# A change to a kernel

A Trainium2 kernel in Tile. Each change is traced through the code before it is run; then its result is given, and at the end why.

## The inputs

The reference program's inputs, by name, type and shape:

~~~text
x: float32 [8, 512, 2048]
ctx_4096: float32 [8, 512, 2048]
mask_Bx1x4096_ff1: float32 [8, 1, 2048]
g_xattn: float32 [1]
g_ffn: float32 [1]
L0_xattn_Wq: float32 [256, 512]
L0_xattn_bq: float32 [256]
L0_xattn_Wk: float32 [256, 512]
L0_xattn_bk: float32 [256]
L0_xattn_Wv: float32 [256, 512]
L0_xattn_bv: float32 [256]
L0_xattn_Wo: float32 [512, 256]
L0_xattn_bo: float32 [512]
L0_ffn_router_weight: float32 [64, 2048]
L0_ffn_router_bias: float32 [64]
L0_ffn_expert_bias: float32 [64, 2048]
~~~

## The kernel

This version passes the check below.

~~~python
import math
from contextlib import ExitStack
import concourse.bass as bass
import concourse.tile as tile
from concourse import mybir
from concourse.masks import make_identity
from concourse._compat import with_exitstack
F32 = mybir.dt.float32
BF16 = mybir.dt.bfloat16
AF = mybir.ActivationFunctionType
ALU = mybir.AluOpType
AX = mybir.AxisListType
PSUM = bass.MemoryType.PSUM
P = 128
EPS = 1e-5
NEG = -1e9
def bf16_terms(value, n):
    import ml_dtypes
    terms = []
    for _ in range(n):
        t = float(ml_dtypes.bfloat16(value))
        terms.append(t)
        value -= t
    assert value == 0.0
    return terms
@with_exitstack
def flamingo_gated_kernel(
    ctx: ExitStack,
    tc: tile.TileContext,
    x: bass.AP,
    c: bass.AP,
    masks: bass.AP,
    g_xattn: bass.AP,
    g_ffn: bass.AP,
    wqT: bass.AP,
    bq: bass.AP,
    wkT: bass.AP,
    bk: bass.AP,
    wvT: bass.AP,
    bv: bass.AP,
    woT: bass.AP,
    bo: bass.AP,
    rwT: bass.AP,
    rb: bass.AP,
    eb: bass.AP,
    out: bass.AP,
):
    nc = tc.nc
    B, D, S = x.shape
    DK = wqT.shape[1]
    E = eb.shape[0]
    H = 8
    DH = DK // H
    W = P
    NM = D // P
    NE = DK // P
    HR = P // DH
    CW = 512
    NCH = S // CW
    NPP = 2
    HW = NPP * W
    NH = CW // HW
    NK = S // P
    KC = CW // P
    NC = B * NCH
    NG = NC * NH
    SPB = NCH * NH
    SW = 512
    scale = 1.0 / math.sqrt(DH)
    const = ctx.enter_context(tc.tile_pool(name="const", bufs=1))
    work = ctx.enter_context(tc.tile_pool(name="work", bufs=2))
    small = ctx.enter_context(tc.tile_pool(name="small", bufs=2))
    ps_sc = ctx.enter_context(tc.tile_pool(name="ps_sc", bufs=1, space=PSUM))
    ps_tr = ctx.enter_context(tc.tile_pool(name="ps_tr", bufs=2, space=PSUM))
    ps_mm = ctx.enter_context(tc.tile_pool(name="ps_mm", bufs=2, space=PSUM))
    ctx.enter_context(tc.manual_schedule())
    def columns(ch):
        return slice((ch % NCH) * CW, (ch % NCH + 1) * CW)
    def rows_of(t, b, cs):
        return t[b, :, cs].rearrange("(m p) s -> p m s", p=P)
    raw, xn, cxs, mks, xr = {}, {}, {}, {}, {}
    def load_raw(b, i):
        m, j = i // (S // SW), i % (S // SW)
        t = work.tile([P, SW], F32, tag="raw", name=f"raw_{b}_{i}")
        nc.sync.dma_start(t, x[b, m * P : (m + 1) * P, j * SW : (j + 1) * SW])
        raw[b, i] = t
    def load_xn(ch):
        t = work.tile([P, NM, CW], F32, tag="xn", name=f"xn_{ch}")
        nc.sync.dma_start(t, rows_of(x, ch // NCH, columns(ch)))
        xn[ch] = t
    def load_cx(ch, h, queue=nc.sync):
        t = work.tile([P, NM, HW], F32, tag="cx", name=f"cx_{ch}_{h}")
        s0 = (ch % NCH) * CW + h * HW
        queue.dma_start(t, rows_of(c, ch // NCH, slice(s0, s0 + HW)))
        cxs[ch, h] = t
    def load_mask(ch):
        t = work.tile([P, CW], F32, tag="mk", name=f"mk_{ch}", bufs=4)
        nc.sync.dma_start(t, masks[ch // NCH, :, columns(ch)].to_broadcast([P, CW]))
        mks[ch] = t
    def load_xr(ch, queue=nc.sync):
        t = work.tile([P, NM, CW], F32, tag="xr", name=f"xr_{ch}", bufs=6)
        queue.dma_start(t, rows_of(x, ch // NCH, columns(ch)))
        xr[ch] = t
    wv_sb = const.tile([P, NM, DK], F32, name="wv_sb")
    wq_sb = const.tile([P, NM, DK], F32, name="wq_sb")
    wk_sb = const.tile([P, NM, DK], F32, name="wk_sb")
    wo_sb = const.tile([P, NE, D], F32, name="wo_sb")
    rw_sb = const.tile([P, NK, E], F32, name="rw_sb")
    eb_sb = const.tile([2 * E, S], F32, name="eb_sb")
    bv_sb = const.tile([P, DK], F32, name="bv_sb")
    rb_sb = const.tile([P, E], F32, name="rb_sb")
    bq_sb = const.tile([P, NE], F32, name="bq_sb")
    bk_sb = const.tile([P, NE], F32, name="bk_sb")
    bo_sb = const.tile([P, NM], F32, name="bo_sb")
    gates = const.tile([P, 2], F32, name="gates")
    nc.scalar.dma_start(bv_sb, bv.partition_broadcast(P))
    nc.sync.dma_start(wv_sb, wvT.rearrange("(m p) e -> p m e", p=P))
    load_cx(0, 0, nc.scalar)
    load_xr(0)
    load_xr(1, nc.scalar)
    load_cx(0, 1)
    load_xr(2)
    load_xr(3, nc.scalar)
    nc.sync.dma_start(wq_sb, wqT.rearrange("(m p) e -> p m e", p=P))
    nc.scalar.dma_start(wk_sb, wkT.rearrange("(m p) e -> p m e", p=P))
    load_mask(0)
    with nc.allow_non_contiguous_dma(reason="short bias vectors onto partitions"):
        nc.scalar.dma_start(bq_sb, bq.rearrange("(t p) -> p t", p=P))
        nc.scalar.dma_start(bk_sb, bk.rearrange("(t p) -> p t", p=P))
        nc.scalar.dma_start(bo_sb, bo.rearrange("(t p) -> p t", p=P))
    nc.scalar.dma_start(gates[:, 0:1], g_xattn.partition_broadcast(P))
    nc.scalar.dma_start(gates[:, 1:2], g_ffn.partition_broadcast(P))
    nc.scalar.dma_start(rb_sb, rb.partition_broadcast(P))
    def load_later_weights():
        nc.sync.dma_start(wo_sb, woT.rearrange("(t p) d -> p t d", p=P))
        nc.sync.dma_start(rw_sb, rwT.rearrange("(k p) e -> p k e", p=P))
        for i in range(2):
            nc.sync.dma_start(eb_sb[i * E : (i + 1) * E, :], eb)
    ident = const.tile([P, P], F32, name="ident")
    make_identity(nc, ident)
    ident2 = const.tile([P, E], F32, name="ident2")
    for i in range(2):
        nc.vector.tensor_copy(
            ident2[i * E : (i + 1) * E, :], ident[i * E : (i + 1) * E, i * E : (i + 1) * E]
        )
    ones = const.tile([P, P], F32, name="ones")
    nc.vector.memset(ones, 1.0)
    negw = const.tile([P, P], BF16, name="negw")
    nc.vector.memset(negw, 0.0)
    terms = bf16_terms(NEG, 3)
    for r in range(HR):
        for i in reversed(range(3)):
            nc.vector.memset(negw[r * DH : r * DH + i + 1, :], terms[i])
    d1, d2 = slice(0, NM // 2), slice(NM // 2, NM)
    ws = [const.tile([P, NM // 2, DK], F32, name=f"ws{i}") for i in (1, 2, 4)]
    ws1, ws2, ws4 = ws
    w11, w12, w21, w22 = wk_sb[:, d1, :], wk_sb[:, d2, :], wq_sb[:, d1, :], wq_sb[:, d2, :]
    def weight_sums():
        nc.gpsimd.tensor_tensor(ws1, w21, w22, ALU.add)
        nc.gpsimd.tensor_tensor(ws2, ws1, w11, ALU.subtract)
        nc.gpsimd.tensor_tensor(ws4, w12, ws2, ALU.subtract)
    def weight_sums_in_place():
        nc.vector.tensor_tensor(w21, w11, w21, ALU.subtract)
        nc.vector.tensor_scalar(w22, w22, -1.0, None, ALU.mult)
    half = const.tile([P, NM], F32, name="half")
    nc.vector.memset(half, -0.5)
    tgates = const.tile([P, 2], F32, name="tgates")
    rwsum = const.tile([P, E], F32, name="rwsum")
    def prepare():
        nc.scalar.activation(tgates, gates, AF.Tanh)
        nc.vector.tensor_scalar_mul(bo_sb, bo_sb, tgates[:, 0:1])
        nc.gpsimd.tensor_scalar_mul(wo_sb, wo_sb, tgates[:, 0:1])
        nc.gpsimd.tensor_scalar_mul(eb_sb, eb_sb, tgates[:, 1:2])
        pr = ps_tr.tile([P, E], F32, tag="tr", name="pr")
        for k in range(NK):
            nc.tensor.matmul(pr, ones, rw_sb[:, k, :], start=(k == 0), stop=(k == NK - 1))
        nc.scalar.copy(rwsum, pr)
    st1, ln1, st2, lns, nmrs = {}, {}, {}, {}, {}
    def aggregate(st, n, name):
        mv = small.tile([P, NM, 2], F32, tag="mv", name=f"mv{name}", bufs=4)
        for m in range(NM):
            nc.vector.bn_aggr(mv[:, m, :], st[:, m, :n, :])
        v = small.tile([P, NM], F32, tag="var", name=f"v{name}")
        nc.vector.tensor_scalar(v, mv[:, :, 1], EPS, None, ALU.add)
        r = small.tile([P, NM], F32, tag="rstd", name=f"rs{name}", bufs=4)
        nc.gpsimd.tensor_tensor(r, v, half, ALU.pow)
        lns[name] = mv, v, r
    def refine(name):
        mv, v, r = lns.pop(name)
        y = small.tile([P, NM], F32, tag="newton", name=f"y{name}")
        nc.vector.tensor_tensor(y, r, r, ALU.mult)
        nc.vector.tensor_tensor(y, y, v, ALU.mult)
        nc.vector.tensor_scalar(y, y, -0.5, 1.5, ALU.mult, ALU.add)
        nc.vector.tensor_tensor(r, r, y, ALU.mult)
        nmean = small.tile([P, NM], F32, tag="nmean", name=f"nmean{name}", bufs=4)
        nc.vector.tensor_scalar(nmean, mv[:, :, 0], -1.0, None, ALU.mult)
        return nmean, r
    def statistics(b, m, piece, x_):
        if b not in st1:
            st1[b] = small.tile([P, NM, S // 512, 6], F32, tag="st1", name=f"st1_{b}")
        nc.vector.bn_stats(st1[b][:, m, piece, :], x_)
    def stats_x(b, i):
        per = S // SW
        m, j = i // per, i % per
        t = raw.pop((b, i))
        for k in range(SW // 512):
            statistics(b, m, j * (SW // 512) + k, t[:, k * 512 : (k + 1) * 512])
    def norm(ch, engines=None):
        nmean, rs = ln1[ch // NCH]
        if ch // NCH not in nmrs:
            nmr = small.tile([P, NM], F32, tag="nmr", name=f"nmr_{ch}")
            nc.vector.tensor_tensor(nmr, nmean, rs, ALU.mult)
            nmrs[ch // NCH] = nmr
        source = xn.get(ch)
        if source is None:
            source = xr[ch]
            xn[ch] = work.tile([P, NM, CW], F32, tag="xn", name=f"xn_{ch}")
        for m in range(NM):
            e = engines[m] if engines else nc.scalar
            if e is nc.scalar:
                e.activation(
                    xn[ch][:, m, :], source[:, m, :], AF.Identity,
                    bias=nmrs[ch // NCH][:, m : m + 1], scale=rs[:, m : m + 1],
                )
                continue
            e.tensor_scalar(
                xn[ch][:, m, :], source[:, m, :], nmean[:, m : m + 1], rs[:, m : m + 1],
                ALU.add, ALU.mult,
            )
    xts = {}
    c1, c2 = slice(0, CW // 2), slice(CW // 2, CW)
    def sums_of_x(ch, k):
        b11, b12 = xn[ch][:, d1, c1], xn[ch][:, d1, c2]
        b21, b22 = xn[ch][:, d2, c1], xn[ch][:, d2, c2]
        if k == 0:
            xts[ch] = work.tile([P, 3, NM // 2, CW // 2], F32, tag="xt", name=f"xt_{ch}", bufs=1)
        t2, t3, t4 = (xts[ch][:, i, :, :] for i in range(3))
        if k == 0:
            nc.gpsimd.tensor_tensor(t3, b22, b12, ALU.subtract)
        elif k == 1:
            nc.gpsimd.tensor_tensor(t2, t3, b11, ALU.add)
        else:
            nc.gpsimd.tensor_tensor(b12, b12, b11, ALU.subtract)
            nc.gpsimd.tensor_tensor(t4, t2, b21, ALU.subtract)
    qss, kss, vTs, m01s, mnegs = {}, {}, {}, {}, {}
    def mask(ch):
        m01 = work.tile([P, CW], F32, tag="m01", name=f"m01_{ch}", bufs=1)
        nc.vector.tensor_scalar(m01, mks[ch], 0.0, scale, ALU.is_gt, ALU.mult)
        mneg = work.tile([P, CW], BF16, tag="mneg", name=f"mneg_{ch}")
        nc.vector.tensor_scalar(mneg, m01, 0.0, None, ALU.is_equal)
        m01s[ch], mnegs[ch] = m01, mneg
        qss[ch] = work.tile([P, NE, CW], F32, tag="qs", name=f"qs_{ch}")
        kss[ch] = work.tile([P, NE, CW], F32, tag="ks", name=f"ks_{ch}")
    late = []
    def product(shape, name, r=None):
        if late:
            late.append(late.pop(0))
            r = late[0]
        if r is not None:
            return ps_sc.tile(shape, F32, tag=f"sc{r}", name=name)
        return ps_mm.tile(shape, F32, tag="mm", name=name)
    def projected(w_sb, ch, e, name):
        pt = product([P, CW], f"{name}_{ch}_{e}")
        for m in range(NM):
            nc.tensor.matmul(
                pt, w_sb[:, m, e * P : (e + 1) * P], xn[ch][:, m, :],
                start=(m == 0), stop=(m == NM - 1),
            )
        return pt
    def queries(ch, e):
        pq = projected(wq_sb, ch, e, "pq")
        nc.vector.tensor_scalar(qss[ch][:, e, :], pq, bq_sb[:, e : e + 1], None, ALU.add)
    def keys(ch, e):
        pk = projected(wk_sb, ch, e, "pk")
        nc.vector.scalar_tensor_tensor(
            kss[ch][:, e, :], pk, bk_sb[:, e : e + 1], m01s[ch], ALU.add, ALU.mult
        )
    def queries_and_keys(ch, e, between):
        es = slice(e * P, (e + 1) * P)
        x_, t_ = xn[ch], xts[ch]
        q, k = qss[ch][:, e, :], kss[ch][:, e, :]
        bq_, bk_, m01 = bq_sb[:, e : e + 1], bk_sb[:, e : e + 1], m01s[ch]
        s1, s5, u2, u4 = (
            work.tile([P, CW // 2], F32, tag=t, name=f"{t}_{ch}_{e}", bufs=1)
            for t in ("s1", "s5", "u2", "u4")
        )
        banks = [product([P, 2, CW // 2], f"qk_{ch}_{e}_0")]
        def block(i, w_, xb):
            out_ = banks[i // 2][:, i % 2, :]
            for j in range(NM // 2):
                nc.tensor.matmul(
                    out_, w_[:, j, es], xb[:, j, :], start=(j == 0), stop=(j == NM // 2 - 1)
                )
            return out_
        p1 = block(0, w11, x_[:, d1, c1])
        p6 = block(1, ws2, t_[:, 0, :, :])
        nc.vector.tensor_copy(s1, p1)
        nc.vector.tensor_tensor(u2, p6, s1, ALU.add)
        banks.append(product([P, 2, CW // 2], f"qk_{ch}_{e}_1"))
        p2 = block(2, w12, x_[:, d2, c1])
        p5 = block(3, ws1, x_[:, d1, c2])
        nc.vector.scalar_tensor_tensor(k[:, c1], p2, bk_, s1, ALU.add, ALU.add)
        nc.vector.tensor_copy(s5, p5)
        nc.gpsimd.tensor_tensor(u4, u2, s5, ALU.add)
        between(0)
        banks.append(product([P, 2, CW // 2], f"qk_{ch}_{e}_2"))
        p7 = block(4, w21, t_[:, 1, :, :])
        p3 = block(5, ws4, x_[:, d2, c2])
        u3 = work.tile([P, CW // 2], F32, tag="s1", name=f"u3_{ch}_{e}", bufs=1)
        nc.vector.scalar_tensor_tensor(u3, p7, bq_, u2, ALU.add, ALU.add)
        nc.gpsimd.tensor_tensor(q[:, c2], u3, s5, ALU.add)
        nc.vector.scalar_tensor_tensor(k[:, c2], p3, bk_, u4, ALU.add, ALU.add)
        between(1)
        banks.append(product([P, 2, CW // 2], f"qk_{ch}_{e}_3"))
        p4 = block(6, w22, t_[:, 2, :, :])
        nc.vector.tensor_tensor(q[:, c1], p4, u3, ALU.add)
        nc.vector.tensor_tensor(k, k, m01, ALU.mult)
    pvs = {}
    def values(ch, h, i, r=None):
        if i == 0:
            pvs[ch, h] = product([P, NPP, DK], f"pv_{ch}_{h}", r)
        cx, pv = cxs[ch, h], pvs[ch, h]
        for m in range(NM):
            nc.tensor.matmul(
                pv[:, i, :], cx[:, m, i * W : (i + 1) * W], wv_sb[:, m, :],
                start=(m == 0), stop=(m == NM - 1),
            )
    def values_out(ch, h):
        pv = pvs.pop((ch, h))
        del cxs[ch, h]
        vT = work.tile([P, NPP, DK], F32, tag="vT", name=f"vT_{ch}_{h}", bufs=4)
        nc.vector.tensor_tensor(vT, pv, bv_sb[:, None, :].to_broadcast([P, NPP, DK]), ALU.add)
        vTs[ch, h] = vT
    pairs = {}
    def scores(g):
        ch, h = g // NH, g % NH
        sc = [ps_sc.tile([P, NPP, NE, W], F32, tag=f"sc{r}", name=f"sc_{g}_{r}") for r in range(HR)]
        rows = [slice(r * DH, (r + 1) * DH) for r in range(HR)]
        bias = mnegs[ch][:, h * HW : (h + 1) * HW].rearrange("p (a w) -> p a w", w=W)
        for r in range(HR):
            nc.tensor.matmul(
                sc[r], negw[rows[r], :],
                bias[rows[r], :, None, :].to_broadcast([DH, NPP, NE, W]),
                start=True, stop=False,
            )
        for i in range(NPP):
            ws = slice(h * HW + i * W, h * HW + (i + 1) * W)
            for e in range(NE):
                for r in range(HR):
                    nc.tensor.matmul(
                        sc[r][:, i, e, :], qss[ch][rows[r], e, ws], kss[ch][rows[r], e, ws],
                        start=False, stop=(i == NPP - 1 and e == NE - 1),
                    )
        nmx = small.tile([P, HR, NPP, NE], F32, tag="nmx", name=f"nmx_{g}")
        at = [work.tile([P, H, W], F32, tag="at", name=f"at_{g}_{i}", bufs=4) for i in range(NPP)]
        rsum = small.tile([P, NPP, H], F32, tag="rsum", name=f"rsum_{g}")
        pairs[g] = {"sc": sc, "nmx": nmx, "at": at, "rsum": rsum, "atT": {}}
    def maxima(g, rs):
        p = pairs[g]
        for r in rs:
            nc.vector.tensor_reduce(p["nmx"][:, r, :, :], p["sc"][r], AX.X, ALU.max, negate=True)
    def exps(g, q):
        p = pairs[g]
        i = q // 2
        for r in (2 * (q % 2), 2 * (q % 2) + 1):
            for e in range(NE):
                h = e * HR + r
                nc.scalar.activation(
                    p["at"][i][:, h, :], p["sc"][r][:, i, e, :], AF.Exp,
                    bias=p["nmx"][:, r, i, e : e + 1], accum_out=p["rsum"][:, i, h : h + 1],
                )
    def divide(g, i, engine=None):
        p = pairs[g]
        rs = p["rsum"][:, i, :]
        nc.vector.reciprocal(rs, rs)
        (engine or nc.gpsimd).tensor_tensor(
            p["at"][i], p["at"][i], rs[:, :, None].to_broadcast([P, H, W]), ALU.mult
        )
    os_ = {}
    def turn(g, k):
        p = pairs[g]
        i, e = k // NE, k % NE
        if e == 0:
            p["atT"][i] = work.tile([P, H, W], F32, tag="atT", name=f"atT_{g}_{i}")
        pt = ps_tr.tile([P, HR, W], F32, tag="tr", name=f"pt_{g}_{k}")
        for r in range(HR):
            nc.tensor.transpose(pt[:, r, :], p["at"][i][:, e * HR + r, :], ident)
        p["pt"] = pt
    def turned(g, k):
        p = pairs[g]
        i, e = k // NE, k % NE
        nc.scalar.copy(p["atT"][i][:, e * HR : (e + 1) * HR, :], p.pop("pt"))
    def weigh(g):
        p = pairs[g]
        ch, hf = g // NH, g % NH
        if late:
            pa = product([P, NE, NPP, W], f"pa_{g}")
        else:
            pa = ps_tr.tile([P, NE, NPP, W], F32, tag="tr", name=f"pa_{g}")
        for i in range(NPP):
            for h in range(H):
                e, r = h // HR, h % HR
                nc.tensor.matmul(
                    pa[r * DH : (r + 1) * DH, e, i, :], vTs[ch, hf][:, i, h * DH : (h + 1) * DH],
                    p["atT"][i][:, h, :], start=True, stop=True,
                )
        p["pa"] = pa
    def weighed(g):
        ch, hf = g // NH, g % NH
        if hf == 0:
            os_[ch] = work.tile([P, NE, CW], F32, tag="o", name=f"o_{ch}")
        nc.scalar.copy(
            os_[ch][:, :, hf * HW : (hf + 1) * HW],
            pairs[g]["pa"].rearrange("p e i w -> p e (i w)"),
        )
        del pairs[g], vTs[ch, hf]
    x1T, lgT, pos, pls = {}, {}, {}, {}
    whole = slice(0, CW)
    halves = [slice(i * HW, (i + 1) * HW) for i in range(NH)]
    def gelu(ch, cs=whole):
        o = os_[ch][:, :, cs]
        nc.scalar.activation(o, o, AF.Gelu)
    def attend(ch, m, cs=whole, r=None):
        po = product([P, CW], f"po_{ch}_{m}_{cs.start}", r)
        for e in range(NE):
            nc.tensor.matmul(
                po[:, cs], wo_sb[:, e, m * P : (m + 1) * P], os_[ch][:, e, cs],
                start=(e == 0), stop=(e == NE - 1),
            )
        xc = xr[ch][:, m, cs]
        t = work.tile([P, CW], F32, tag="x1T", name=f"t_{ch}_{m}_{cs.start}", bufs=4)
        nc.vector.scalar_tensor_tensor(
            t[:, cs], po[:, cs], bo_sb[:, m : m + 1], mks[ch][:, cs], ALU.add, ALU.mult
        )
        nc.gpsimd.tensor_tensor(xc, t[:, cs], xc, ALU.add)
    st2n = {}
    def statistics2(ch, m, cs=whole):
        b = ch // NCH
        if b not in st2:
            st2[b] = small.tile([P, NM, NCH + 1, 6], F32, tag="st2", name=f"st2_{b}")
        n = st2n.get((b, m), 0)
        st2n[b, m] = n + 1
        nc.vector.bn_stats(st2[b][:, m, n, :], xr[ch][:, m, cs])
    def turn_x(ch, k):
        px = ps_tr.tile([P, NM, P], F32, tag="tr", name=f"px_{ch}_{k}")
        for m in range(NM):
            nc.tensor.transpose(px[:, m, :], xr[ch][:, m, k * P : (k + 1) * P], ident)
        t = work.tile([P, NM, P], F32, tag="x1T", name=f"x1T_{ch}_{k}", bufs=4)
        nc.scalar.copy(t, px)
        x1T[ch, k] = t
    def logits(ch):
        pl = product([P, D], f"pl_{ch}")
        for k in range(KC):
            rows = slice((k % 2) * E, (k % 2 + 1) * E)
            nc.tensor.matmul(
                pl[rows, :], rw_sb[:, (ch % NCH) * KC + k, :],
                x1T.pop((ch, k)).rearrange("p m d -> p (m d)"),
                start=(k < 2), stop=(k >= KC - 2),
            )
        pls[ch] = pl
    def logits_out(ch):
        b = ch // NCH
        pl = pls.pop(ch)
        if ch % NCH == 0:
            lgT[b] = work.tile([P, D], F32, tag="lgT", name=f"lgT_{b}", bufs=1)
            nc.vector.tensor_copy(lgT[b], pl)
        else:
            nc.vector.tensor_tensor(lgT[b], pl, lgT[b], ALU.add)
    experts = {}
    def gather(b):
        pg = ps_tr.tile([P, NM, E], F32, tag="tr", name=f"pg_{b}")
        t = lgT.pop(b)
        for m in range(NM):
            nc.tensor.matmul(
                pg[:, m, :], t[:, m * P : (m + 1) * P], ident2, start=True, stop=True
            )
        lg = small.tile([P, NM, E], F32, tag="lg", name=f"lg_{b}", bufs=1)
        nc.scalar.copy(lg, pg)
        experts[b]["lg"] = lg
    def choose(b):
        t = experts[b]
        lg, rs, nmean = t["lg"], t["rs"], t["nmean"]
        for m in range(NM):
            nc.vector.scalar_tensor_tensor(
                lg[:, m, :], rwsum, nmean[:, m : m + 1], lg[:, m, :], ALU.mult, ALU.add
            )
        for m in range(NM):
            nc.vector.scalar_tensor_tensor(
                lg[:, m, :], lg[:, m, :], rs[:, m : m + 1], rb_sb, ALU.mult, ALU.add
            )
        nm = small.tile([P, NM], F32, tag="nm", name=f"nm_{b}")
        nc.vector.tensor_reduce(nm, lg, AX.X, ALU.max, negate=True)
        es = small.tile([P, NM], F32, tag="es", name=f"es_{b}")
        t.update(es=es, nm=nm)
    def choose_exps(b):
        t = experts[b]
        lg, es, nm = t["lg"], t["es"], t["nm"]
        for m in range(NM):
            nc.scalar.activation(
                lg[:, m, :], lg[:, m, :], AF.Exp, bias=nm[:, m : m + 1],
                accum_out=es[:, m : m + 1],
            )
    def select(b):
        t = experts[b]
        lg, es = t["lg"], t["es"]
        nc.vector.reciprocal(es, es)
        nc.vector.tensor_tensor(lg, lg, es[:, :, None].to_broadcast([P, NM, E]), ALU.mult)
        top = small.tile([P, NM, 8], F32, tag="top", name=f"top_{b}")
        rest = small.tile([P, NM, E], F32, tag="rest", name=f"rest_{b}", bufs=1)
        for m in range(NM):
            nc.vector.max(top[:, m, :], lg[:, m, :])
        for m in range(NM):
            nc.vector.match_replace(rest[:, m, :], top[:, m, :], lg[:, m, :], 0.0)
        nc.vector.tensor_tensor(rest, lg, rest, ALU.subtract)
        a = small.tile([P, NM], F32, tag="xa", name=f"xa_{b}")
        d = small.tile([P, NM], F32, tag="xd", name=f"xd_{b}")
        nc.vector.tensor_reduce(a, top, AX.X, ALU.add)
        nc.vector.tensor_tensor(a, a, t["rs"], ALU.mult)
        nc.vector.tensor_scalar_mul(a, a, tgates[:, 1:2])
        nc.vector.tensor_tensor(d, a, t["nmean"], ALU.mult)
        nc.vector.tensor_scalar(a, a, 1.0, None, ALU.add)
        t.update(a=a, d=d, rest=rest)
    def turn_weights(b):
        t = experts[b]
        rest = t.pop("rest")
        wT = small.tile([P, NM // 2, P], F32, tag="wT", name=f"wT_{b}", bufs=1)
        pw = product([P, NM // 2, P], f"pw_{b}", None if late else 1)
        for mp in range(NM // 2):
            nc.tensor.transpose(
                pw[:, mp, :], rest[:, 2 * mp : 2 * mp + 2, :].rearrange("p m e -> p (m e)"), ident
            )
        nc.scalar.copy(wT, pw)
        t["wT"] = wT
    def scale_x(b, k, on_act=False):
        t = experts[b]
        j, mp = k // 2, k % 2
        for m in (2 * mp, 2 * mp + 1):
            xc = xr[b * NCH + j][:, m, :]
            a, d = t["a"][:, m : m + 1], t["d"][:, m : m + 1]
            if on_act:
                nc.scalar.activation(xc, xc, AF.Identity, bias=d, scale=a)
            else:
                nc.gpsimd.tensor_scalar(xc, xc, a, d, ALU.mult, ALU.add)
    def mix(b, k):
        t = experts[b]
        j, mp = k // 2, k % 2
        ch, js = b * NCH + j, slice(j * CW, (j + 1) * CW)
        pb = []
        for i in range(2):
            rows = slice(i * E, (i + 1) * E)
            pt = product([P, CW], f"pb_{b}_{k}_{i}")
            nc.tensor.matmul(pt, t["wT"][rows, mp, :], eb_sb[rows, js], start=True, stop=True)
            pb.append(pt)
        for i in range(2):
            xc = xr[ch][:, 2 * mp + i, :]
            nc.vector.tensor_tensor(xc, pb[i], xc, ALU.add)
        nc.sync.dma_start(
            rows_of(out, b, columns(ch))[:, 2 * mp : 2 * mp + 2, :],
            xr[ch][:, 2 * mp : 2 * mp + 2, :],
        )
        if mp == 1:
            del xr[ch]
    def whole_values(ch, h):
        for i in range(NPP):
            values(ch, h, i)
        values_out(ch, h)
    def piece_of_first(j):
        for m in range(NM):
            statistics(0, m, j, xr[j][:, m, :])
    for i in range(NPP):
        values(0, 0, i)
    load_cx(1, 0)
    piece_of_first(0)
    values_out(0, 0)
    piece_of_first(1)
    for i in range(NPP):
        values(0, 1, i)
    load_cx(1, 1)
    load_later_weights()
    piece_of_first(2)
    values_out(0, 1)
    piece_of_first(3)
    aggregate(st1.pop(0), S // 512, "1_0")
    mask(0)
    ln1[0] = refine("1_0")
    norm(0, [nc.vector, nc.gpsimd] * 2)
    for i in range(NPP):
        values(1, 0, i)
    values_out(1, 0)
    weight_sums()
    for e in range(NE):
        queries(0, e)
    weight_sums_in_place()
    norm(1, [nc.gpsimd] * 4)
    sums_of_x(1, 0)
    for e in range(NE):
        keys(0, e)
    sums_of_x(1, 1)
    sums_of_x(1, 2)
    whole_values(1, 1)
    nc.scalar.activation(tgates, gates, AF.Tanh)
    nc.vector.tensor_scalar_mul(bo_sb, bo_sb, tgates[:, 0:1])
    load_mask(1)
    NPIECE = NM * S // SW
    queue = [(b, i) for b in range(1, B) for i in range(NPIECE)]
    for i in range(2):
        load_raw(*queue.pop(0))
    def router_sums():
        pr = ps_tr.tile([P, E], F32, tag="tr", name="pr")
        for k in range(NK):
            nc.tensor.matmul(pr, ones, rw_sb[:, k, :], start=(k == 0), stop=(k == NK - 1))
        nc.scalar.copy(rwsum, pr)
    LAG = 12
    PER = NPIECE // SPB
    last = NC - 1
    pieces_left = [(b, i) for b in range(1, B) for i in range(NPIECE)]
    for g in range(NG - NH):
        ch, h = g // NH, g % NH
        even = h == 0
        nxt = ch + 1
        g1 = g - 1 if g >= 1 else None
        g2 = g - 2 if g >= 2 else None
        n_pieces = [2, 4, 4, 3, 3][g] if g < 5 else PER
        pieces = [pieces_left.pop(0) for _ in range(n_pieces) if pieces_left]
        mb, mk = (g - LAG) // SPB, (g - LAG) % SPB
        steps = [mk] if mb >= 0 else []
        xch = ch - 2 if even and ch >= 2 else None
        lch = ch - 2 if not even and ch >= 2 else None
        pch = ch - 1 if not even and ch >= 1 else None
        vals = [] if nxt in (1, last) else [(nxt, h)]
        b4 = ch // NCH - 1
        fin = g % SPB if b4 >= 0 else None
        def turn_(k):
            if g1 is not None:
                turn(g1, k)
                turned(g1, k)
        def turn_x_(k):
            if xch is not None:
                turn_x(xch, k)
        if even:
            if nxt > 1:
                load_cx(nxt, 1)
            if nxt < last and nxt + 1 >= NCH:
                load_xn(nxt + 1)
        elif nxt < last:
            load_cx(nxt + 1, 0)
        if even and NCH <= ch - 1:
            load_xr(ch - 1)
        scores(g)
        if g2 is not None:
            weigh(g2)
            weighed(g2)
        maxima(g, (0, 1))
        maxima(g, (2, 3))
        exps(g, 0)
        if even:
            if xch is not None:
                for m in (2, 3):
                    attend(xch, m)
                del os_[xch], mks[xch]
            exps(g, 1)
            mask(nxt)
            turn_(0)
            turn_(1)
            exps(g, 2)
            exps(g, 3)
            if fin != 4:
                for k in steps:
                    scale_x(mb, k)
            divide(g, 0)
            if g == 0:
                load_mask(2)
        else:
            if lch is not None:
                logits(lch)
                logits_out(lch)
            turn_(0)
            if fin == 5 and b4 + 2 < B:
                aggregate(st1.pop(b4 + 2), S // 512, f"1_{b4 + 2}")
            if g == 5:
                aggregate(st1.pop(1), S // 512, "1_1")
            for k in steps:
                scale_x(mb, k)
            if pch is not None:
                gelu(pch)
        def between(i):
            if even:
                turn_x_(i)
            elif i == 0:
                turn_(1)
                exps(g, 1)
                if fin == 3:
                    gather(b4)
            else:
                exps(g, 2)
                turn_(2)
                if pch is not None and nxt < last:
                    load_mask(nxt + 1)
        queries_and_keys(nxt, h, between)
        if not even:
            exps(g, 3)
            divide(g, 0)
        if fin == 5 and b4 + 2 < B:
            ln1[b4 + 2] = refine(f"1_{b4 + 2}")
        if g == 5:
            ln1[1] = refine("1_1")
        if fin == 3:
            choose(b4)
        if not even and nxt < last:
            norm(nxt + 1)
            sums_of_x(nxt + 1, 0)
        divide(g, 1)
        if fin == 4:
            select(b4)
        if even and xch is not None:
            for m in range(NM):
                statistics2(xch, m)
        def stats():
            for b, i in pieces:
                stats_x(b, i)
                if queue:
                    load_raw(*queue.pop(0))
        if fin != 4:
            stats()
        if fin == 2:
            aggregate(st2.pop(b4), NCH, f"2_{b4}")
        if even:
            turn_x_(2)
            for c_, h_ in vals:
                values(c_, h_, 0, 0)
                turn_(2)
                values(c_, h_, 1)
            if not vals:
                turn_(2)
            for c_, h_ in vals:
                values_out(c_, h_)
            if fin == 4:
                stats()
            turn_x_(3)
            if fin == 4:
                turn_weights(b4)
            turn_(3)
            if fin == 4:
                for k in steps:
                    scale_x(mb, k)
            if fin == 2:
                nmean, rs = refine(f"2_{b4}")
                experts[b4] = {"nmean": nmean, "rs": rs}
        else:
            turn_(3)
            if fin == 3:
                choose_exps(b4)
            for c_, h_ in vals:
                values(c_, h_, 0, 0)
                values(c_, h_, 1)
                values_out(c_, h_)
            if pch is not None:
                for m in (0, 1):
                    attend(pch, m, r=m + 1)
            if nxt < last:
                sums_of_x(nxt + 1, 1)
                sums_of_x(nxt + 1, 2)
        if g == 1:
            router_sums()
            nc.gpsimd.tensor_scalar_mul(wo_sb, wo_sb, tgates[:, 0:1])
        if g == 3:
            nc.gpsimd.tensor_scalar_mul(eb_sb, eb_sb, tgates[:, 1:2])
        for k in steps:
            mix(mb, k)
    z, b, h0 = last, B - 1, NG - NH
    load_xr(z - 1)
    scores(h0)
    weigh(h0 - 2)
    weighed(h0 - 2)
    maxima(h0, (0, 1))
    maxima(h0, (2, 3))
    exps(h0, 0)
    for m in (2, 3):
        attend(z - 2, m)
    for k in (2, 3):
        scale_x(b - 1, k)
    exps(h0, 1)
    divide(h0, 0)
    turn(h0 - 1, 0)
    turned(h0 - 1, 0)
    values(z, 0, 0)
    turn(h0 - 1, 1)
    turned(h0 - 1, 1)
    values(z, 0, 1)
    values_out(z, 0)
    exps(h0, 2)
    exps(h0, 3)
    divide(h0, 1)
    turn_x(z - 2, 0)
    values(z, 1, 0)
    turn_x(z - 2, 1)
    values(z, 1, 1)
    values_out(z, 1)
    for m in range(NM):
        statistics2(z - 2, m)
    turn(h0 - 1, 2)
    turned(h0 - 1, 2)
    turn_x(z - 2, 2)
    mix(b - 1, 2)
    turn(h0 - 1, 3)
    turned(h0 - 1, 3)
    turn_x(z - 2, 3)
    mix(b - 1, 3)
    load_xr(z)
    g = h0 + 1
    scores(g)
    weigh(g - 2)
    weighed(g - 2)
    maxima(g, (0, 1))
    maxima(g, (2, 3))
    logits(z - 2)
    logits_out(z - 2)
    exps(g, 0)
    for k in (0, 1):
        turn(g - 1, k)
        turned(g - 1, k)
    exps(g, 1)
    divide(g, 0)
    for k in (2, 3):
        turn(g - 1, k)
        turned(g - 1, k)
    exps(g, 2)
    for k in (4, 5, 6, 7):
        scale_x(b - 1, k)
    mix(b - 1, 4)
    weigh(g - 1)
    weighed(g - 1)
    exps(g, 3)
    divide(g, 1)
    for k in (0, 1):
        turn(g, k)
        turned(g, k)
    gelu(z - 1)
    mix(b - 1, 5)
    for k in (2, 3):
        turn(g, k)
        turned(g, k)
    late += [0, 1, 2, 3, None, None]
    weigh(g)
    weighed(g)
    gelu(z)
    mix(b - 1, 6)
    for m in range(NM):
        attend(z - 1, m)
    mix(b - 1, 7)
    for k in range(KC):
        attend(z, k)
        turn_x(z - 1, k)
    spare = small.tile([P, 1], F32, name="spare")
    nc.scalar.activation(spare, half[:, 0:1], AF.Exp)
    logits(z - 1)
    logits_out(z - 1)
    for m in range(NM):
        statistics2(z - 1, m)
        statistics2(z, m)
    for k in range(KC):
        turn_x(z, k)
    aggregate(st2.pop(b), NCH, f"2_{b}")
    logits(z)
    logits_out(z)
    nmean, rs = refine(f"2_{b}")
    experts[b] = {"nmean": nmean, "rs": rs}
    gather(b)
    choose(b)
    choose_exps(b)
    select(b)
    turn_weights(b)
    for k in range(2 * NCH):
        scale_x(b, k, k % 2 == 0)
    for k in range(2 * NCH):
        mix(b, k)
_TRANSPOSED = ["L0_xattn_Wq", "L0_xattn_Wk", "L0_xattn_Wv", "L0_xattn_Wo", "L0_ffn_router_weight"]
_INS = [
    "x", "ctx_4096", "mask_Bx1x4096_ff1", "g_xattn", "g_ffn",
    "L0_xattn_Wq", "L0_xattn_bq", "L0_xattn_Wk", "L0_xattn_bk", "L0_xattn_Wv", "L0_xattn_bv",
    "L0_xattn_Wo", "L0_xattn_bo",
    "L0_ffn_router_weight", "L0_ffn_router_bias", "L0_ffn_expert_bias",
]
_OUT = ((8, 512, 2048), "float32")
def kernel(**inputs):
    import numpy as np
    import concourse.bacc as bacc
    from concourse.bass_utils import run_bass_kernel_spmd
    nc = bacc.Bacc("TRN2", target_bir_lowering=False, num_devices=1)
    arrays, args = {}, []
    for name in _INS:
        a = np.asarray(inputs[name])
        a = np.ascontiguousarray(a.T if name in _TRANSPOSED else a)
        arrays[f"in_{name}"] = a
        args.append(
            nc.dram_tensor(f"in_{name}", a.shape, mybir.dt.from_np(a.dtype), kind="ExternalInput").ap()
        )
    shape, dtype = _OUT
    res = nc.dram_tensor(
        "out_dram", shape, mybir.dt.from_np(np.dtype(dtype)), kind="ExternalOutput"
    ).ap()
    with tile.TileContext(nc) as tc:
        flamingo_gated_kernel(tc, *args, res)
    r = run_bass_kernel_spmd(nc, [arrays], core_ids=[0])
    return r.results[0]["out_dram"]
~~~

## The check

Each version is built for the chip and then run in the instruction-level simulator with its race detector on. The run must end, and the outputs must be finite and agree with the reference within bounds. A version can fail by a data race, a semaphore race, a deadlock, NaN or inf, wrong values, a read of memory that it has not written, or a refusal by the build. The simulator fills memory that was never written with NaN and refuses most reads of bytes that still belong to an earlier tile. Tile gives a tile its slot at its first write; tiles of one tag take their slots in the order in which the code first writes them, while other ready work may be reordered; a deadlock over slots is found when the kernel is built. The race detector takes semaphore waits and drains, with what follows from them, as order. Queue order serves between TensorE's matmuls and transposes, except in the row-tile case below; on another engine it does not order a compute instruction's write after an earlier compute instruction's read, whatever the distance. It also counts as data races, when nothing orders them, two engines on one PSUM bank and 32-partition quadrant, reads included; two matmuls from different row tiles of one tiling mode into one bank and quadrant; and two Pool instructions in which different Q7 cores both read or both write the same 16 partitions, the cores being counted from each operand's start partition. A wait on an engine's compute instruction covers its earlier compute instructions. Most reads of SBUF or PSUM bytes last written under another tensor's name are refused, padding included.

## Change 1, to the kernel above

~~~diff
--- before.py
+++ after.py
@@ -205,7 +205,7 @@
         t = raw.pop((b, i))
         for k in range(SW // 512):
             statistics(b, m, j * (SW // 512) + k, t[:, k * 512 : (k + 1) * 512])
-    def norm(ch, engines=None):
+    def norm(ch, ms=range(NM), engines=None):
         nmean, rs = ln1[ch // NCH]
         if ch // NCH not in nmrs:
             nmr = small.tile([P, NM], F32, tag="nmr", name=f"nmr_{ch}")
@@ -215,7 +215,7 @@
         if source is None:
             source = xr[ch]
             xn[ch] = work.tile([P, NM, CW], F32, tag="xn", name=f"xn_{ch}")
-        for m in range(NM):
+        for m in ms:
             e = engines[m] if engines else nc.scalar
             if e is nc.scalar:
                 e.activation(
@@ -583,7 +583,7 @@
     aggregate(st1.pop(0), S // 512, "1_0")
     mask(0)
     ln1[0] = refine("1_0")
-    norm(0, [nc.vector, nc.gpsimd] * 2)
+    norm(0, engines=[nc.vector, nc.gpsimd] * 2)
     for i in range(NPP):
         values(1, 0, i)
     values_out(1, 0)
@@ -591,7 +591,7 @@
     for e in range(NE):
         queries(0, e)
     weight_sums_in_place()
-    norm(1, [nc.gpsimd] * 4)
+    norm(1, engines=[nc.gpsimd] * 4)
     sums_of_x(1, 0)
     for e in range(NE):
         keys(0, e)
@@ -706,10 +706,11 @@
             ln1[1] = refine("1_1")
         if fin == 3:
             choose(b4)
+        divide(g, 1)
         if not even and nxt < last:
-            norm(nxt + 1)
+            if (nxt + 1) % NCH == 0:
+                norm(nxt + 1)
             sums_of_x(nxt + 1, 0)
-        divide(g, 1)
         if fin == 4:
             select(b4)
         if even and xch is not None:
@@ -732,6 +733,8 @@
                 values(c_, h_, 1)
             if not vals:
                 turn_(2)
+            if nxt < last and (nxt + 1) % NCH:
+                norm(nxt + 1, (0, 1))
             for c_, h_ in vals:
                 values_out(c_, h_)
             if fin == 4:
@@ -740,6 +743,8 @@
             if fin == 4:
                 turn_weights(b4)
             turn_(3)
+            if nxt < last and (nxt + 1) % NCH:
+                norm(nxt + 1, (2, 3))
             if fin == 4:
                 for k in steps:
                     scale_x(mb, k)
~~~

### Trace

1. The diff, hunk by hunk.
   - Hunk 1: `norm(ch, ms=range(NM), engines=None)` gains a second positional parameter, a choice of the m slices.
   - Hunk 2: the loop becomes `for m in ms:`. It touches `xn[ch]` (tag "xn", work pool, bufs=2), `source`, and `nmrs`.
   - Hunks 3 and 4: `norm(0, ...)` and `norm(1, ...)` pass `engines=` by keyword.
   - Hunk 5: `divide(g, 1)` moves above the odd-step block, and `norm(nxt + 1)` there runs only when `(nxt + 1) % NCH == 0`.
   - Hunk 6: on an even step, `norm(nxt + 1, (0, 1))` is added before `values_out`.
   - Hunk 7: on an even step, `norm(nxt + 1, (2, 3))` is added after `turn_(3)`.

2. Constants: x is (8, 512, 2048), so B=8, D=512, S=2048. NM=4, CW=512, NCH=4, NC=32, NH=2, NG=64, SPB=8, last=31. The main loop runs g from 0 to 61, with ch=g//2 and nxt=ch+1.

3. Hunks 3 and 4. Is any call left that passes engines positionally? The calls are `norm(0, engines=[nc.vector, nc.gpsimd] * 2)`, `norm(1, engines=[nc.gpsimd] * 4)`, `norm(nxt + 1)`, and the two new ones. None puts a list of engines in `ms`. Both prologue calls take all four slices, since `ms` defaults to `range(NM)`.

4. Hunk 5, the moved divide. `divide(g, 1)` reads `p["rsum"][:, 1, :]` and `p["at"][1]`, which `exps(g, 2)` and `exps(g, 3)` write. On an odd step `exps(g, 2)` is issued in `between(1)`, and `exps(g, 3)` stands right after `queries_and_keys`. On an even step both come earlier still. The producers therefore precede the divide in code order, and Tile places the semaphores for the dependency. The move only puts this Pool work ahead of `sums_of_x(nxt + 1, 0)`.

5. Which chunks use which path? The chunk normalised is nxt+1 = ch+2, from 2 to 30 while nxt<31.
   - Chunks 4, 8, ..., 28 have remainder 0 and keep the odd-step call. They need the statistics of a new batch: at g=5, ch=2, nxt+1=4, and `ln1[1] = refine("1_1")` precedes `norm(4)`. For fin==5 the same holds with `ln1[b4 + 2]`.
   - Chunks 2, 3, 5, 6, 7, 9, ... are normalised on the even step. Their batch's `ln1` exists: chunk 2 at g=0 uses `ln1[0]` from the prologue, and chunk 5 at g=6 uses `ln1[1]` from g=5.

6. Slots of tag "xn" (two). xn_0 and xn_1 take them in the prologue. The new first write of xn_2 comes at g=0. xn_0's last readers are `queries(0, e)` and `keys(0, e)`, all earlier in the code, so xn_2 can take xn_0's slot. xn_1 is still in use by `queries_and_keys(1, ...)` at g=0 and g=1. No cycle over slots arises here.

7. The source of the values, on the ordinary trip (chunk 5, g=6). `load_xn(nxt + 1)` runs at the top of the even step because nxt+1=5 is at least NCH. It fills all of xn_5 by DMA and sets `xn[5]`. Then `norm(5, (0, 1))` finds `source = xn.get(ch)`, the loaded tile, and normalises slices 0 and 1 in place. `norm(5, (2, 3))` finds the same tile and normalises slices 2 and 3, which still hold the DMA's data. Each slice is normalised once. `nmrs[1]` is already set by chunk 4, so `nmr` is not rebuilt. This path is consistent.

8. The source on the first trip, g=0, chunk 2. Here nxt=1, and `if nxt < last and nxt + 1 >= NCH` is 2 >= 4, false, so no `load_xn(2)` is made. `norm(2, (0, 1))` gets None from `xn.get(2)` and runs `source = xr[ch]` and `xn[ch] = work.tile([P, NM, CW], F32, tag="xn", ...)`. ScalarE writes xn_2[:, 0, :] and xn_2[:, 1, :] from xr_2.
   Does the second call still take xr_2 as its source? It evaluates `source = xn.get(ch)` afresh. The dictionary now holds xn_2, which the first call put there, so `if source is None` is false and `source` is xn_2 itself.

9. The consequence. `norm(2, (2, 3))` issues an activation with output `xn[ch][:, 2, :]` and input `source[:, 2, :]`, which is the same xn_2[:, 2, :]. Does anything write xn_2 slices 2 and 3 earlier? The writers of an xn tile are `load_xn`, `norm`, and `sums_of_x` (through `b12`, the slices d1 only). `load_xn(2)` is not run; the first `norm` wrote slices 0 and 1 only; `sums_of_x(2, ...)` comes at g=1. So no one writes those bytes under the name xn_2.
   They hold the normalised slices 2 and 3 of chunk 0, written under xn_0 in the slot that xn_2 inherits. The check refuses most reads of bytes last written under another tensor's name.

10. Could the read escape through the old version's form? Before, one call ran all four m with `source` bound once to xr_2, so the lookup happened a single time. Splitting the call removes exactly that. Chunk 3 at g=2 repeats the fault (nxt+1=3, below NCH).

11. Remaining places. `sums_of_x(nxt + 1, 0)` at the odd step reads xn tiles after both halves in code order; "xt" has bufs=1, and xt_2 is first written after `queries_and_keys(1, 1)`, as before. The added ScalarE activations use operands `nmr` and `rs` of shape [P, 1] in SBUF, legal for ACTIVATE: the Trainium skill gives per-partition pointer bias and scale. No PSUM bank, shape or pool size changes, so space is untouched.

12. Weighing. Slots, operand legality and dependencies show no earlier failure at build. The read of xn_2[:, 2, :] at g=0 is certain on any schedule, since no instruction writes those bytes under that name first. Were the bytes merely stale, values would come out wrong, but the refusal of the read meets it first. The forecast is a read of memory that still holds another tile's data.

Verdict before the run: it reads memory that it has not written, or goes out of bounds (chance of passing: 3 in 100).

### Result

The version read memory that it had not written, or went out of bounds.

~~~text
RuntimeError: Attempt to read data for sbuf tensor xn_2_387 (id: 75) accessed memory that's potentially conflicting with
  - xn_0_213 (line 217, id: 50)
~~~

## Trying a fix

Steps 8 and 9 found this fault. The refused tensor `xn_2_387` is chunk 2's tile; `xn_0_213` is the earlier owner of its slot. Both calls must read `xr[ch]`; choosing the source by `ch < NCH` supplies that and mends chunk 3 as well.

~~~diff
--- before.py
+++ after.py
@@ -212,7 +212,6 @@
             nc.vector.tensor_tensor(nmr, nmean, rs, ALU.mult)
             nmrs[ch // NCH] = nmr
-        source = xn.get(ch)
-        if source is None:
-            source = xr[ch]
+        source = xr[ch] if ch < NCH else xn[ch]
+        if ch not in xn:
             xn[ch] = work.tile([P, NM, CW], F32, tag="xn", name=f"xn_{ch}")
         for m in ms:
~~~

Chunks 0 to 3 now read `xr` in every call, and the tile is made only once; later chunks still work in place on `load_xn` data. `xr_2` and `xr_3` remain unmodified until `attend`, well after both halves. No tile or byte is added. The remaining risk is an ordering fault in the earlier normalisation, hidden so far; the slot's previous readers and the batch statistics all precede it, so a pass is likely. Chance of passing: 93 in 100.

The patched version passed the check.

The run confirms that the patched version passes the check, both halves of chunks 2 and 3 included; the patched version was not run on a chip. The patch cures the fault: the later call for those chunks reads `xr[ch]` again. Its lines make no further tile and give up no part of the change. The printed code shows no other call that needs the same repair.

## Why change 1 failed

The deciding rule, that most reads of bytes last written under another tensor's name are refused, is the check's; the repeated lookup is in the code. Before the change a single call bound `source` once for all four m, which protected the same lines. A chip would be harmed too: by the code, slices 2 and 3 of chunk 2 would be computed from another chunk's normalised data instead of x (not run).

The trace in hindsight. Steps 8 and 9 decided it, and they hold.

Step 5 is false where it says "from 2 to 30 while nxt<31": nxt reaches 30 under that test, so nxt+1 runs to 31. The finding does not rest on it.

Step 4 is false where it says that the move "only puts this Pool work ahead of `sums_of_x(nxt + 1, 0)`": the divide also moves ahead of the `norm(nxt + 1)` that stays there for every fourth chunk, and its `nc.vector.reciprocal(rs, rs)` is VectorE work. The finding does not rest on that either.

The first result settles which fault is met first. Step 10's repeat at g=2 was not reached in that run; the patched version passes that point too.

To carry over. When a call that allocates and caches a tile on first use is split into several calls, trace its lookup anew for the second call: a source chosen by whether the cache is empty can then turn into the half-filled destination.
